# A change to a kernel

A Trainium2 kernel in Tile for eight cores. Each change is traced through the code before it is run; then its result is given, and at the end why.

## The reference

~~~python
import numpy as np
import jax
import jax.numpy as jnp
def _softmax(x, axis=-1):
    return jax.nn.softmax(x, axis=axis)
def _gelu(x):
    return jax.nn.gelu(x, approximate=True)
def _silu(x):
    return jax.nn.silu(x)
def _sigmoid(x):
    return jax.nn.sigmoid(x)
def _layernorm(x, axis=-1, eps=1e-05):
    m = jnp.mean(x, axis=axis, keepdims=True)
    v = jnp.var(x, axis=axis, keepdims=True)
    return (x - m) / jnp.sqrt(v + eps)
def _scatter_add(tgt, idx, src, axis=0):
    return tgt.at[idx].add(src)
def _segment_sum(src, seg, n):
    return jax.ops.segment_sum(src, seg, n)
kernel_name = 'mk_rec_standalone_d1_rec_r8_cd14e1'
def setup_float32(seed: int=0):
    np.random.seed(seed)
    _w = jnp.asarray
    def _rec_inputs():
        import jax
        import jax.numpy as jnp
        _rk = jax.random.key(0)
        r_F = -7.10856e-05 + 0.999911 * jax.random.normal(jax.random.fold_in(_rk, 1), (2048, 64, 128), jnp.float32)
        return r_F
    r_F = _rec_inputs()
    def _L0_rec_setup():
        import jax, jax.numpy as jnp
        import numpy as np
        B, NF, D = (1024, 64, 128)
        key = jax.random.key(0)
        k1, k2, k3, k4 = jax.random.split(key, 4)
        F = jax.random.normal(k1, (B, NF, D), dtype=jnp.float32)
        W = jax.random.normal(k2, (NF, NF, D), dtype=jnp.float32) * 0.05
        K_w = jax.random.normal(k3, (D, D), dtype=jnp.float32) * (1.0 / np.sqrt(D))
        Q_w = jax.random.normal(k4, (D, D), dtype=jnp.float32) * (1.0 / np.sqrt(D))
        return {'F': F, 'W': W, 'K_w': K_w, 'Q_w': Q_w}
    _L0_rec_all = _L0_rec_setup()
    _L0_rec_in = {k: v for k, v in _L0_rec_all.items() if k in ('W', 'K_w', 'Q_w')}
    del _L0_rec_all
    return {'r_F': r_F, 'L0_rec_W': _L0_rec_in['W'], 'L0_rec_K_w': _L0_rec_in['K_w'], 'L0_rec_Q_w': _L0_rec_in['Q_w']}
def reference_float32(r_F, L0_rec_W, L0_rec_K_w, L0_rec_Q_w):
    import jax
    import jax.numpy as jnp
    def _L0_rec_ref(F, W, K_w, Q_w):
        import jax, jax.numpy as jnp
        import numpy as np
        B, NF, D = (1024, 64, 128)
        Kf = jnp.einsum('bjd,ed->bje', F, K_w)
        S = jnp.einsum('bid,bjd->bij', F, Kf)
        out = jnp.einsum('bij,ijd->bid', S, W)
        out = out + jnp.einsum('bid,ed->bie', F, Q_w)
        return out
    y = _L0_rec_ref(r_F, L0_rec_W, L0_rec_K_w, L0_rec_Q_w)
    return y
_drawn_inputs = setup_float32
def setup_float32(seed=0):
    import zlib
    import numpy as np
    out = dict(_drawn_inputs(seed))
    spreads = {}
    factors = {}
    for name, (base, spread) in spreads.items():
        noise = np.random.default_rng([zlib.crc32(name.encode()), seed]).standard_normal(out[name].shape)
        drawn = base * np.exp(spread * noise) if base else spread * noise
        out[name] = jnp.asarray(drawn.astype(out[name].dtype))
    for name, factor in factors.items():
        out[name] = (out[name] * factor).astype(out[name].dtype)
    return out
def setup_inputs():
    return {k: jnp.asarray(v).astype(jnp.bfloat16) for k, v in setup_float32(0).items()}
def reference(**inputs):
    out = reference_float32(**{k: v.astype(jnp.float32) for k, v in inputs.items()})
    return jax.tree.map(lambda v: v.astype(jnp.bfloat16), out)
~~~

## The kernel

This version passes the check below.

~~~python
import contextlib
import numpy as np
from concourse import mybir
import concourse.bass as bass
from concourse.kernels.custom_comms.operand import get_peer_info
from concourse.libnrt import PhysicalAddress
from concourse.replica_groups import logical_to_physical_core_id
from concourse.masks import make_identity
BF = mybir.dt.bfloat16
F32 = mybir.dt.float32
ET = mybir.EngineType
NF, D = 64, 128
ROUNDS = [16] + [32] * 8 + [16]
NE = 3
NR = len(ROUNDS)
EARLY = sum(ROUNDS[:NE])
RU = 4
FBUFS = 2
FIRST = [(0, 0, 0), (0, 0, 1), (0, 2, 0), (0, 0, 4), (0, 1, 1), (0, 1, 4), (0, 2, 1),
         (0, 3, 0), (0, 2, 4), (0, 3, 1), (0, 3, 4), (1, 0, 0),
         (1, 0, 1), (1, 2, 0), (1, 0, 4), (1, 1, 1), (1, 1, 4), (1, 2, 1), (2, 0, 0), (1, 2, 4)]
UNITS = [(r, slice(t, t + 8)) for r, nb in enumerate(ROUNDS) for t in range(0, nb // 2, 8)]
ORDER = [0, 1, 4, 5, 2, 3, 6, 7]
def place(arm):
    return ORDER.index(arm.logical % 8)
def places(r):
    return range(8) if r < NE else sorted(ORDER.index(q) for q in range(1, 5)) if r == NR - 1 else range(1, 8)
def groups(u):
    return [(1, 4), (4, 8)] if u < 9 else [(1, 8)]
def pieces(u):
    t = UNITS[u][1].start
    cuts = {0: [0, 2, 4, 6, 8], 1: [0, 2, 4, 8], 3: [0, 8]}.get(u, [0, 4, 8] if u < 6 else [0, 8])
    return [slice(t + a, t + b) for a, b in zip(cuts, cuts[1:])]
def input_shard_spec():
    return {}
def diag(ap, step, n):
    l = [list(x) for x in ap.ap]
    return bass.AP(ap.tensor, ap.offset, l[:2] + [[step, n]] + l[2:])
def rank_pa(arm, rank):
    logical = arm.logical - arm.logical % 8 + rank
    phys = logical_to_physical_core_id(logical, arm.node_id_4)
    return PhysicalAddress.from_phys(phys, node_id=arm.node_id_4)
def batch0(q, r):
    n = ROUNDS[r]
    if r < NE:
        return 8 * sum(ROUNDS[:r]) + q * n
    if r == NR - 1:
        return 8 * EARLY + (ORDER[q] - 1) * n
    return 8 * EARLY + 4 * ROUNDS[-1] + 7 * sum(ROUNDS[NE:r]) + ((q if r == NE else ORDER[q]) - 1) * n
def rows(x, b0, nb):
    return x[b0:b0 + nb].rearrange("b (h t) d -> (b h) t d", t=nb // 2)
def kernel(tc, ins, outs):
    nc = tc.nc
    F, W, Kw, Qw = ins["r_F"], ins["L0_rec_W"], ins["L0_rec_K_w"], ins["L0_rec_Q_w"]
    out = outs[0]
    with contextlib.ExitStack() as es:
        E = es.enter_context
        const = E(tc.sbuf_pool(name="const", bufs=1))
        opool = E(tc.sbuf_pool(name="opool", bufs=1))
        work = E(tc.sbuf_pool(name="work", bufs=1))
        loads = E(tc.sbuf_pool(name="loads", bufs=1))
        rpool = E(tc.sbuf_pool(name="rpool", bufs=1))
        psum = E(tc.psum_pool(name="psum", bufs=1))
        osb = [opool.tile([128, nb // 2, D], BF, name=f"o{r}") for r, nb in enumerate(ROUNDS)]
        recv = [rpool.tile([128, 7, 8, D], BF, name=f"recv{k}") for k in range(RU)]
        wt = [const.tile([128, 16, D], BF, name=f"wt{k}") for k in range(2)]
        wsh = [const.tile([128, 2, D], BF, name=f"wsh{k}") for k in range(2)]
        ksb = const.tile([128, D], BF, name="ksb")
        qsb = const.tile([128, D], BF, name="qsb")
        qT = const.tile([128, D], BF, name="qT")
        ident = const.tile([128, 128], BF, name="ident")
        warm = const.tile([128, 512], BF, name="warm")
        scr = const.tile([128, 8], BF, name="scr")
        fts = {}
        def f_tile(r):
            T = ROUNDS[r] // 2
            bufs = 1 if T == 8 else FBUFS
            fts[r] = loads.tile([128, T, D], BF, name=f"f{T}", tag=f"f{T}", bufs=bufs)
        for r in range(NE + 1):
            f_tile(r)
        pid = nc.scalar.partition_id()
        lsem = [tc.alloc_semaphore(f"ld{k}") for k in range(2)]
        def load_f(r):
            f_tile(r)
            n = ROUNDS[r]
            with tc.tile_critical(name=f"load{r}", done={(lsem[r % 2], 16): [fts[r]]}):
                nc.scalar.dma_start(
                    out=fts[r][:], in_=rows(F[bass.ds(pid * n + batch0(0, r), n)], 0, n),
                    cond=(pid != 0), cond_hint=True).then_inc(lsem[r % 2], 16)
        E(tc.manual_schedule())
        NU = len(UNITS)
        NC = NU - RU
        NP = sum(len(groups(u)) * len(pieces(u)) for u in range(RU))
        cc = E(tc.collective(replica_groups=[list(range(8))], shared_outs=[x[:] for x in recv] + [x[:] for x in wt],
                             sems=NP + RU + 3, alternate_barrier_sems=True))
        it = iter(cc.sems)
        rs = [[[next(it) for _ in groups(u)] for _ in pieces(u)] for u in range(RU)]
        for u in range(RU, NU):
            rs.append([p[-len(groups(u)):] for p in rs[u - RU][-len(pieces(u)):]])
        cs = [next(it) for _ in range(RU)]
        wsem = [next(it) for _ in range(2)]
        done = next(it)
        nc.gpsimd.dma_start(out=ksb[:], in_=Kw[:, :])
        make_identity(nc, ident[:])
        nc.vector.memset(warm[:], 0.0)
        nc.gpsimd.dma_start(out=qsb[:], in_=Qw[:, :])
        nc.scalar.copy(scr[:], warm[:, 0:8])
        st = {nb: [const.tile([128, 32, 128], BF, name=f"st{nb}_{k}") for k in range(nb // 16)] for nb in (16, 32)}
        nc.vector.memset(st[16][0][:], 0.0)
        nc.gpsimd.memset(st[32][0][:], 0.0)
        def after(x, y):
            tc.add_manual_dep(x.ins, y.ins.name, mybir.DependencyInfo(
                mybir.DependencyClass.Sync, mybir.DependencyReason.DATA))
        for arm in tc.SwitchCoreId([ET.SP], n=128):
            me = arm.logical % 8
            f0, f1 = (rows(F, batch0(place(arm), r), ROUNDS[r]) for r in range(2))
            for h in range(2):
                nc.sync.dma_start(out=fts[0][:, h * 4:h * 4 + 4], in_=f0[:, h * 4:h * 4 + 4])
            for k in range(2):
                for h in range(2):
                    i0 = h * 32 + (me // 2) * 8 + k * 4 + (me % 2) * 2
                    last_shard = nc.sync.dma_start(out=wsh[k][h * 64:h * 64 + 64],
                                                   in_=W[i0:i0 + 2].rearrange("i j d -> j i d"))
                nc.sync.dma_start(out=fts[1][:, k * 8:k * 8 + 8], in_=f1[:, k * 8:k * 8 + 8])
        for k in range(2):
            inc = cc.remote_dma_broadcast_einops(wt[k][:].rearrange("p (r u) d -> p r (u d)", r=8),
                                                 wsh[k][:].rearrange("p u d -> p (u d)"),
                                                 remote_sem=wsem[k], repeat="R p f -> S p R f", local_sem=done)
            cc.wait_inc(wsem[k], inc, acquire=[wt[k][:]])
        nc.gpsimd.memset(st[32][1][:], 0.0)
        def evac(e, o, i):
            return nc.vector.tensor_copy(o, i) if e == 0 else nc.scalar.copy(o, i)
        pw = psum.tile([128, 512], F32, name="pw", tag="o1")
        def filler(n):
            for _ in range(n):
                nc.tensor.matmul(pw[:, 0:128], warm[:, 0:128], warm[:, 0:128], start=True, stop=True)
        ctx, left = {}, {}
        def begin(r):
            nb = ROUNDS[r]
            c = dict(nb=nb, T=nb // 2, nih=128 // nb, A=64 // nb, g={})
            c["ft"] = work.tile([128, nb, 64], BF, name="ft", tag="ft", bufs=3)
            c["ftc"] = c["ft"][:].rearrange("d b i -> d (b i)")
            c["ftf"] = c["ft"][:].rearrange("d b (h t) -> d (b h) t", t=c["T"])
            c["S"] = st[nb][r % len(st[nb])]
            ctx[r] = c
        def TR(r, k, tag=None):
            c = ctx[r]
            if r == 0:
                for h in range(2):
                    p = psum.tile([128, 4, 128], BF, name="pft", tag=f"{('ft', 's')[h]}{k}")
                    for t in range(2):
                        nc.tensor.transpose(p[:, t, :], fts[r][:, k * 4 + h * 2 + t, :], ident[:])
                    t0 = k * 4 + h * 2
                    evac(h, c["ftf"][:, :, t0:t0 + 2].rearrange("d p t -> d t p"), p[:, 0:2])
                return
            p = psum.tile([128, 4, 128], BF, name="pft", tag=tag or f"ft{k % 2}")
            for t in range(4):
                nc.tensor.transpose(p[:, t, :], fts[r][:, k * 4 + t, :], ident[:])
            evac(k % 2, c["ftf"][:, :, k * 4:k * 4 + 4].rearrange("d p t -> d t p"), p[:])
        def G(r, ch, tag=None):
            c = ctx[r]
            c["g"][ch] = g = work.tile([128, 512], BF, name="g", tag=f"g{ch % 2}", bufs=2)
            n = 256 if r == 0 else 512
            for h in range(512 // n):
                pg = psum.tile([128, n], F32, name="pg", tag=f"{('g', 'ft')[ch]}{h}" if r == 0 else tag or f"g{ch % 2}")
                b = ch * 512 + h * n
                nc.tensor.matmul(pg[:], ksb[:], c["ftc"][:, b:b + n], start=True, stop=True)
                evac(ch % 2 if r else h, g[:, h * n:(h + 1) * n], pg[:])
        def SS(r, ch, tag=None):
            c = ctx[r]
            A, T, nih, e, g = c["A"], c["T"], c["nih"], ch % 2, c["g"][ch]
            ps = psum.tile([128, 4, 128], F32, name="ps", tag=tag or f"s{e}")
            for q in range(4):
                b = ch * 512 + q * 128
                nc.tensor.matmul(ps[:, q, :], c["ftc"][:, b:b + 128], g[:, q * 128:q * 128 + 128],
                                 start=(q == 0), stop=(q == 3))
            n = T // (2 if r == 0 else 1)
            for t0 in range(0, T, n):
                for bp in range(2):
                    for ihp in range(2):
                        hs = slice(ihp * 64, ihp * 64 + 64)
                        c0 = bp * 64 + ihp * 32
                        src = ps[bp * 64:bp * 64 + 64, :, c0:c0 + 32].rearrange(
                            "p q (a t) -> p q a t", a=A)[:, :, :, t0:t0 + n]
                        b0 = ch * 8 + bp
                        base = c["S"][hs, t0 * A:(t0 + n) * A:A].rearrange("p t (b h) -> p h b t", h=nih)[
                            :, ihp * A, b0:ch * 8 + 8:2]
                        evac(e, diag(base, 128 + 1, A), src)
        def O(r, k, hs=None):
            c = ctx[r]
            A, T, S = c["A"], c["T"], c["S"]
            n = 2 if r == 0 or (r, k) == (1, 0) else 4
            for h in hs or range(4 // n):
                po = psum.tile([128, n, 128], F32, name="po", tag=f"o{(k + h + (n == 2 and r)) % 2}")
                t0 = k * 4 + h * n
                for t in range(n):
                    nc.tensor.matmul(po[:, t, :], c["ftf"][:, :, t0 + t], qT[:], start=(t == 0), stop=False)
                for t in range(n):
                    for a in range(A):
                        x = a * T + t0 + t
                        nc.tensor.matmul(po[:, t, :], S[:, (t0 + t) * A + a, :],
                                         wt[(x >> 2) & 1][:, (x >> 3) * 4 + (x & 3), :],
                                         start=False, stop=(t == n - 1 and a == A - 1))
                left[r, k, h] = evac(1 if (r, k) == (0, 1) else (k + h) % 2, osb[r][:, t0:t0 + n, :], po[:])
        def C(r):
            return ROUNDS[r] // 8
        def run(items):
            for x in items:
                x[0](*x[1:])
        def load(r):
            if NE < r < NR:
                load_f(r)
        def load_next(r):
            for arm in tc.SwitchCoreId([ET.SP], n=128):
                me = place(arm)
                if me in places(r):
                    src = rows(F, batch0(me, r), ROUNDS[r])
                    n = 8 if me else 16
                    for t in range(0, 16, n):
                        ld = nc.sync.dma_start(out=fts[r][:, t:t + n], in_=src[:, t:t + n])
                        after(ld, left[r - 2, t // 8, 0] if me else last_shard)
        def q_transpose():
            pq = psum.tile([128, 128], BF, name="pq", tag="g0")
            nc.tensor.transpose(pq[:], qsb[:], ident[:])
            nc.scalar.copy(qT[:], pq[:])
        run([(filler, 18), (begin, 0), (TR, 0, 0), (TR, 0, 1), (filler, 6),
             (G, 0, 0), (G, 0, 1), (SS, 0, 0), (q_transpose,), (SS, 0, 1),
             (filler, 2), (begin, 1), (TR, 1, 0), (TR, 1, 1), (O, 0, 0),
             (TR, 1, 2, "g0"), (TR, 1, 3, "g1"), (O, 0, 1, [0]), (load_next, 2),
             (G, 1, 0, "ft0"), (G, 1, 1, "ft1"), (G, 1, 2), (G, 1, 3),
             (SS, 1, 0), (SS, 1, 1), (O, 0, 1, [1]), (SS, 1, 2, "ft0"), (SS, 1, 3, "ft1"),
             (begin, 2), (TR, 2, 0, "g0"), (TR, 2, 1, "g1"), (O, 1, 0), (TR, 2, 2), (TR, 2, 3), (O, 1, 1), (load_next, 3),
             (G, 2, 0), (G, 2, 1), (O, 1, 2), (SS, 2, 0), (SS, 2, 1), (G, 2, 2), (G, 2, 3), (O, 1, 3),
             (SS, 2, 2), (SS, 2, 3), (load, 4), (begin, 3), (TR, 3, 0), (TR, 3, 1), (O, 2, 0), (TR, 3, 2), (TR, 3, 3),
             (O, 2, 1), (G, 3, 0), (G, 3, 1), (begin, 4), (O, 2, 2), (SS, 3, 0), (SS, 3, 1), (G, 3, 2), (G, 3, 3),
             (TR, 4, 0), (TR, 4, 1), (O, 2, 3), (SS, 3, 2), (SS, 3, 3), (TR, 4, 2), (TR, 4, 3), (load, 5)])
        def has(f, r, k):
            if r < NR and k < C(r):
                f(r, k)
        for r in range(3, NR):
            if r + 2 < NR:
                begin(r + 2)
            O(r, 0)
            has(G, r + 1, 0), has(G, r + 1, 1)
            O(r, 1)
            has(O, r, 2)
            has(SS, r + 1, 0), has(SS, r + 1, 1)
            has(O, r, 3)
            has(G, r + 1, 2), has(G, r + 1, 3)
            has(TR, r + 2, 0), has(TR, r + 2, 1)
            has(SS, r + 1, 2), has(SS, r + 1, 3)
            has(TR, r + 2, 2), has(TR, r + 2, 3)
            load(r + 3)
        SP = nc.sync
        def store(r, q0, q1, buf, ts):
            nb, T, n = ROUNDS[r], ROUNDS[r] // 2, q1 - q0
            b0 = batch0(q0, r)
            dst = out[b0:b0 + n * nb].rearrange("(q b) (h t) d -> q (b h) t d", q=n, t=T)
            dst = dst.rearrange("q p t d -> p q t d")[:, :, ts]
            SP.dma_start(out=dst.rearrange("p q t d -> p q (t d)"), in_=buf.rearrange("p q t d -> p q (t d)"))
        for arm in tc.SwitchCoreId([ET.Pool, ET.SP], n=128):
            me = place(arm)
            if me == 0:
                peers = {q: (rank_pa(arm, ORDER[q]), get_peer_info(arm.pa, rank_pa(arm, ORDER[q])).peer_dma_mask)
                         for q in range(1, 8)}
                inc = [0] + [bin(get_peer_info(pa, arm.pa).peer_dma_mask).count("1") for pa, _ in peers.values()]
                cc.wait_entry_barrier(synchronizes=[x[:] for x in recv])
                def arrive(u):
                    r, ts = UNITS[u]
                    for k, p in enumerate(pieces(u)):
                        for (q0, q1), sem in zip(groups(u), rs[u][k]):
                            cc.wait_inc(sem, sum(inc[q] for q in range(q0, q1) if q in places(r)), acquire=[
                                recv[u % RU][:, q0 - 1:q1 - 1, p.start - ts.start:p.stop - ts.start]])
                acks = 0
                for u in range(RU):
                    arrive(u)
                todo = {}
                for u, (r, ts) in enumerate(UNITS):
                    for k, p in enumerate(pieces(u)):
                        for q0, q1 in ([(0, 1)] if r < NE else []) + groups(u):
                            todo[u, k, q0] = (q1, p)
                for u in range(2):
                    todo[u, 0, 0] = (1, slice(0, todo.pop((u, 1, 0))[1].stop))
                order = FIRST + [x for x in todo if x not in FIRST]
                for n, (u, k, q0) in enumerate(order):
                    r, ts = UNITS[u]
                    buf = recv[u % RU]
                    q1, p = todo[u, k, q0]
                    step = max(1, 8 // (p.stop - p.start))
                    for q in range(q0, q1, step):
                        if q not in places(r):
                            continue
                        e = min(q + step, q1)
                        src = buf[:, q - 1:e - 1, p.start - ts.start:p.stop - ts.start] if q else osb[r][:, p].unsqueeze(1)
                        store(r, q, e, src, p)
                    if u in [x[0] for x in order[n + 1:]]:
                        continue
                    if u < NC:
                        for q in places(UNITS[u + RU][0]):
                            if q:
                                pa, m = peers[q]
                                cc.remote_sem_update(cs[u % RU], pid=pa.pnc, routing_id=pa.rid,
                                                     dma_engine_mask=m & -m, release=[buf[:]], local_sem=done)
                                acks += 1
                        arrive(u + RU)
                cc.wait_inc(done, acks + 2 * nc.gpsimd.remote_dma_broadcast_local_sem_inc, block_collective=True)
            else:
                dst = rank_pa(arm, 0)
                m = get_peer_info(arm.pa, dst).peer_dma_mask
                sent = 0
                for u, (r, ts) in enumerate(UNITS):
                    if me not in places(r):
                        continue
                    if u >= RU:
                        cc.wait_inc(cs[u % RU], 1, block_collective=True)
                    for k, p in enumerate(pieces(u)):
                        sem = rs[u][k][[q0 <= me < q1 for q0, q1 in groups(u)].index(True)]
                        cc.remote_dma(recv[u % RU][:, me - 1, p.start - ts.start:p.stop - ts.start], osb[r][:, p],
                                      remote_sem=sem, pid=dst.pnc, routing_id=dst.rid, dma_engine_mask=m, local_sem=done)
                        sent += bin(m).count("1")
                cc.wait_inc(done, sent + 2 * nc.gpsimd.remote_dma_broadcast_local_sem_inc, block_collective=True)
~~~

## The check

Each version is built for the chip and then run in the instruction-level simulator with its race detector on. The run must end, and the outputs must be finite and agree with the reference within bounds. A version can fail by a data race, a semaphore race, a deadlock, NaN or inf, wrong values, a read of memory that it has not written, or a refusal by the build. The simulator fills memory that was never written with NaN and refuses most reads of bytes that still belong to an earlier tile. Tile gives a tile its slot at its first write; tiles of one tag take their slots in the order in which the code first writes them, while other ready work may be reordered; a deadlock over slots is found when the kernel is built.

## Change 1, to the kernel above

~~~diff
--- before.py
+++ after.py
@@ -10,21 +10,21 @@
 F32 = mybir.dt.float32
 ET = mybir.EngineType
 NF, D = 64, 128
-ROUNDS = [16] + [32] * 8 + [16]
+ROUNDS = [16] * 2 + [32] * 8
 NE = 3
 NR = len(ROUNDS)
 EARLY = sum(ROUNDS[:NE])
 RU = 4
 FBUFS = 2
-FIRST = [(0, 0, 0), (0, 0, 1), (0, 2, 0), (0, 0, 4), (0, 1, 1), (0, 1, 4), (0, 2, 1),
-         (0, 3, 0), (0, 2, 4), (0, 3, 1), (0, 3, 4), (1, 0, 0),
-         (1, 0, 1), (1, 2, 0), (1, 0, 4), (1, 1, 1), (1, 1, 4), (1, 2, 1), (2, 0, 0), (1, 2, 4)]
+LAST = 6
+FIRST = [(0, 0, 0), (0, 0, 1), (0, 2, 0), (0, 0, 4), (0, 1, 1), (0, 1, 4), (0, 3, 0), (0, 2, 1), (0, 2, 4),
+         (0, 3, 1), (0, 3, 4), (1, 0, 0), (1, 0, 1), (1, 2, 0), (1, 0, 4), (1, 1, 1), (1, 1, 4), (1, 2, 1), (2, 0, 0), (1, 2, 4)]
 UNITS = [(r, slice(t, t + 8)) for r, nb in enumerate(ROUNDS) for t in range(0, nb // 2, 8)]
 ORDER = [0, 1, 4, 5, 2, 3, 6, 7]
 def place(arm):
     return ORDER.index(arm.logical % 8)
 def places(r):
-    return range(8) if r < NE else sorted(ORDER.index(q) for q in range(1, 5)) if r == NR - 1 else range(1, 8)
+    return range(8) if r < NE else sorted(ORDER.index(q) for q in range(1, LAST + 1)) if r == NR - 1 else range(1, 8)
 def groups(u):
     return [(1, 4), (4, 8)] if u < 9 else [(1, 8)]
 def pieces(u):
@@ -46,7 +46,7 @@
         return 8 * sum(ROUNDS[:r]) + q * n
     if r == NR - 1:
         return 8 * EARLY + (ORDER[q] - 1) * n
-    return 8 * EARLY + 4 * ROUNDS[-1] + 7 * sum(ROUNDS[NE:r]) + ((q if r == NE else ORDER[q]) - 1) * n
+    return 8 * EARLY + LAST * ROUNDS[-1] + 7 * sum(ROUNDS[NE:r]) + ((q if r == NE else ORDER[q]) - 1) * n
 def rows(x, b0, nb):
     return x[b0:b0 + nb].rearrange("b (h t) d -> (b h) t d", t=nb // 2)
 def kernel(tc, ins, outs):
@@ -74,8 +74,7 @@
         fts = {}
         def f_tile(r):
             T = ROUNDS[r] // 2
-            bufs = 1 if T == 8 else FBUFS
-            fts[r] = loads.tile([128, T, D], BF, name=f"f{T}", tag=f"f{T}", bufs=bufs)
+            fts[r] = loads.tile([128, T, D], BF, name=f"f{T}", tag=f"f{T}", bufs=FBUFS)
         for r in range(NE + 1):
             f_tile(r)
         pid = nc.scalar.partition_id()
@@ -88,6 +87,8 @@
                     out=fts[r][:], in_=rows(F[bass.ds(pid * n + batch0(0, r), n)], 0, n),
                     cond=(pid != 0), cond_hint=True).then_inc(lsem[r % 2], 16)
         E(tc.manual_schedule())
+        make_identity(nc, ident[:])
+        nc.gpsimd.dma_start(out=ksb[:], in_=Kw[:, :])
         NU = len(UNITS)
         NC = NU - RU
         NP = sum(len(groups(u)) * len(pieces(u)) for u in range(RU))
@@ -100,13 +101,12 @@
         cs = [next(it) for _ in range(RU)]
         wsem = [next(it) for _ in range(2)]
         done = next(it)
-        nc.gpsimd.dma_start(out=ksb[:], in_=Kw[:, :])
-        make_identity(nc, ident[:])
         nc.vector.memset(warm[:], 0.0)
         nc.gpsimd.dma_start(out=qsb[:], in_=Qw[:, :])
         nc.scalar.copy(scr[:], warm[:, 0:8])
         st = {nb: [const.tile([128, 32, 128], BF, name=f"st{nb}_{k}") for k in range(nb // 16)] for nb in (16, 32)}
         nc.vector.memset(st[16][0][:], 0.0)
+        nc.vector.memset(fts[NE][:], 0.0)
         nc.gpsimd.memset(st[32][0][:], 0.0)
         def after(x, y):
             tc.add_manual_dep(x.ins, y.ins.name, mybir.DependencyInfo(
@@ -121,7 +121,7 @@
                     i0 = h * 32 + (me // 2) * 8 + k * 4 + (me % 2) * 2
                     last_shard = nc.sync.dma_start(out=wsh[k][h * 64:h * 64 + 64],
                                                    in_=W[i0:i0 + 2].rearrange("i j d -> j i d"))
-                nc.sync.dma_start(out=fts[1][:, k * 8:k * 8 + 8], in_=f1[:, k * 8:k * 8 + 8])
+                nc.sync.dma_start(out=fts[1][:, k * 4:k * 4 + 4], in_=f1[:, k * 4:k * 4 + 4])
         for k in range(2):
             inc = cc.remote_dma_broadcast_einops(wt[k][:].rearrange("p (r u) d -> p r (u d)", r=8),
                                                  wsh[k][:].rearrange("p u d -> p (u d)"),
@@ -225,13 +225,12 @@
             nc.scalar.copy(qT[:], pq[:])
         run([(filler, 18), (begin, 0), (TR, 0, 0), (TR, 0, 1), (filler, 6),
              (G, 0, 0), (G, 0, 1), (SS, 0, 0), (q_transpose,), (SS, 0, 1),
-             (filler, 2), (begin, 1), (TR, 1, 0), (TR, 1, 1), (O, 0, 0),
-             (TR, 1, 2, "g0"), (TR, 1, 3, "g1"), (O, 0, 1, [0]), (load_next, 2),
-             (G, 1, 0, "ft0"), (G, 1, 1, "ft1"), (G, 1, 2), (G, 1, 3),
-             (SS, 1, 0), (SS, 1, 1), (O, 0, 1, [1]), (SS, 1, 2, "ft0"), (SS, 1, 3, "ft1"),
-             (begin, 2), (TR, 2, 0, "g0"), (TR, 2, 1, "g1"), (O, 1, 0), (TR, 2, 2), (TR, 2, 3), (O, 1, 1), (load_next, 3),
-             (G, 2, 0), (G, 2, 1), (O, 1, 2), (SS, 2, 0), (SS, 2, 1), (G, 2, 2), (G, 2, 3), (O, 1, 3),
-             (SS, 2, 2), (SS, 2, 3), (load, 4), (begin, 3), (TR, 3, 0), (TR, 3, 1), (O, 2, 0), (TR, 3, 2), (TR, 3, 3),
+             (filler, 2), (begin, 1), (TR, 1, 0), (TR, 1, 1), (O, 0, 0), (O, 0, 1, [0]), (load_next, 2),
+             (G, 1, 0), (O, 0, 1, [1]), (G, 1, 1), (SS, 1, 0), (SS, 1, 1),
+             (begin, 2), (TR, 2, 0), (TR, 2, 1), (O, 1, 0), (TR, 2, 2), (TR, 2, 3), (O, 1, 1), (load_next, 3),
+             (G, 2, 0), (G, 2, 1), (G, 2, 2, "ft0"), (G, 2, 3, "ft1"),
+             (SS, 2, 0), (SS, 2, 1), (SS, 2, 2, "g0"), (SS, 2, 3, "g1"),
+             (load, 4), (begin, 3), (TR, 3, 0), (TR, 3, 1), (O, 2, 0), (TR, 3, 2), (TR, 3, 3),
              (O, 2, 1), (G, 3, 0), (G, 3, 1), (begin, 4), (O, 2, 2), (SS, 3, 0), (SS, 3, 1), (G, 3, 2), (G, 3, 3),
              (TR, 4, 0), (TR, 4, 1), (O, 2, 3), (SS, 3, 2), (SS, 3, 3), (TR, 4, 2), (TR, 4, 3), (load, 5)])
         def has(f, r, k):
~~~

### Trace

**Step 1, the hunks in order.**
- `ROUNDS = [16] * 2 + [32] * 8`: shapes of `osb`, `fts`, `ft`; the choice of `st`; `UNITS`; `EARLY`.
- `LAST = 6` and a swap in `FIRST`: the root's store order, and `places` of the last round.
- `batch0`: `4 * ROUNDS[-1]` becomes `LAST * ROUNDS[-1]`.
- `f_tile`: tag `f8` goes from 1 to 2 slots.
- `make_identity` and the `ksb` load move before the collective.
- `nc.vector.memset(fts[NE][:], 0.0)` is new.
- The `fts[1]` load shrinks to four t per piece.
- The `run` list: rounds 1 and 2 are reordered, with other PSUM tags.

**Step 2, batch cover.** `EARLY` = 16+16+32 = 64, so rounds 0 to 2 cover 0..511.
Round 9 has `n` = 32. `places(9)` takes the indices in `ORDER` of 1..6, which are 1,4,5,2,3,6, sorted to 1..6. `ORDER[q] - 1` over those gives 0,3,4,1,2,5, so 512..703 is covered once.
Round 3 starts at 64*8 + 6*32 = 704. Rounds 3..8 take 224 each, which ends at 704 + 1344 = 2048. The cover is exact.
`load_f(9)` on pid 7 reads 7*32 + (512-32) = 704..735, in bounds and never sent.

**Step 3, units and semaphores.** There are 1+1+16 = 18 units, as before. Units 0 and 1 are rounds 0 and 1; 2,3 are round 2; 4,5 round 3; 16,17 round 9. `NP` = 2*(4+3+2+1) = 20, unchanged.
Can a store of several places hit a layout that is not linear in q? Pieces shorter than 8 exist only for u < 6, that is rounds 0..3. For r < NE the base is `q * n`, and for r == NE it is `q if r == NE`, both linear. Unit 6 (round 4) has one piece of 8, so `step` is 1.
At units 16,17 the group is (1,8). The root sums `inc` over 1..6 and skips q = 7 in the stores. Place 7 skips at `if me not in places(r)`. Acks for those units go only to `places(9)`. Sends, waits and acks match.
A sender's second send on a slot follows its wait on `cs[u % RU]`, and the root acks only after the stores of that buffer, through `release=[buf[:]]`. No second ack can be pending on one `cs`.

**Step 4, `FIRST`.** Every key must be in `todo`. Unit 0 has k 0..3, with (0,1,0) popped into (0,0,0). Unit 1 has k 0..2, with (1,1,0) popped and (1,2,0) kept. (2,0,0) exists because unit 2 is round 2 < NE; it stores `osb[2][:, 0:4]`. No popped key is listed.
(2,0,0) stands before (1,2,4): SP on the root then waits for `O(2,0)`, which needs no later SP work. No cycle results.

**Step 5, `st[16][0]` shared by rounds 0 and 1.** `st[nb][r % len(st[nb])]` gives index 0 for both. Does SS of round 1 overwrite what O of round 0 still reads? The list has `(O, 0, 1, [1])` before `(SS, 1, 0)`, so all reads of round 0 are traced first and Tile orders the write after them. Both rounds have T = 8 and A = 4, so the same positions are written and the zeros stay.
Round 2 uses `st[32][0]` and round 3 `st[32][1]`; both memsets come before any SS of those rounds.

**Step 6, round 1 at width 16.** `C(1)` = 2. TR(1,0) and TR(1,1) read t 0..7 of a tile with T = 8, filled by `k * 4:k * 4 + 4` for k = 0,1. G(1,0..1) cover 1024 columns. O(1,0) takes n = 2 with tags o1 then o0; O(1,1) takes n = 4 with o1.
`load_next(2)` needs `left[0,0,0]` and `left[0,1,0]`, set by O(0,0) and O(0,1,[0]). `load_next(3)` needs `left[1,0,0]` and `left[1,1,0]`, set by O(1,0) and O(1,1). Every key exists when used.

**Step 7, PSUM tags.** G(2,2,"ft0") follows TR(2,2) on ft0, whose evacuation on VectorE was issued earlier. G(2,3,"ft1") follows TR(2,3), evacuated on ScalarE. SS(2,2,"g0") follows G(2,0), and SS(2,3,"g1") follows G(2,1). TR(3,0) takes ft0 after the evacuation of G(2,2); G(3,0) takes g0 after SS(2,2). Each tag has its own bank.
In SBUF, `g0` has two slots for G(2,0) and G(2,2), both live until SS(2,0) and SS(2,2); G(1,0) was released at SS(1,0). No wait points forward.
Within a bank of SS or O only the first matmul has `start`. The other columns find their bits clear and overwrite, as the Trainium skill's page on PSUM states.

**Step 8, `fts` on place 0.** Formerly both `f16` slots were loaded on every core by rounds 1 and 2. Now only round 2 loads on place 0, since `places(3)` excludes it. Does place 0 transpose unwritten bytes in round 3? `nc.vector.memset(fts[NE][:], 0.0)` writes the whole tile on all cores, which closes it. The later DMA on places 1..7 writes the same tile, so Tile orders it after the memset.

**Step 9, slot order of `f16`.** The memset makes `fts[3]` the first writer and `fts[2]` the second. `(load, 4)` comes before TR(3,*). Which slot does `fts[4]` get?
All reads of `fts[2]`, TR(2,0..3), are earlier in the code, so its slot is free by then; `fts[3]` is still unread. An allocator taking from released slots gives that of `fts[2]`, which on place 0 holds loaded finite data.
A strict rotation would pick `fts[3]`'s slot. The load on the ScalarE queue would then wait for TR(3,3), which needs ft1 evacuated by ScalarE behind that load: a cycle. Tile's allocation is described as from a free pool, so the first reading stands, with some doubt.
Load 5 follows TR(3,*) and TR(4,*), so it is free of this.

**Step 10, last rounds.** Round 9 now has C = 4. At r = 7 the loop runs TR(9,0..3), at r = 8 G and SS, at r = 9 O(9,0..3). `load(9)` is issued at r = 6, after TR(8,*). The `ft` tag has three slots, and begin(r+2) at r reuses that of r-1, whose O is done.

**Step 11, moved lines and space.** `ident` and `ksb` are written earlier, still ahead of their readers. `f8` grows by 2 KiB per partition, and the printed tiles total about 155 KiB against some 208 KiB usable.

**Step 12, weighing.** No certain fault was found. The riskiest new access is place 0's read of `fts[3]`, closed by the memset; the remaining risk is the slot given to `fts[4]`, which would show as a deadlock. The forecast is a pass.

Verdict before the run: it passes the check (chance of passing: 73 in 100).

### Result

The version passed the check.

## Why change 1 passed

A near version produced NaN or inf:

~~~text
concourse.bass_interp.WorkerFailure: Worker process crashed during simulation: 1 (exit code 1)
Worker 1 raised bass_rust.NonfiniteError: pft_1960 has 65536 nan elements, 100%
~~~

From that version to this one:

~~~diff
--- before.py
+++ after.py
@@ -107,4 +107,5 @@
         st = {nb: [const.tile([128, 32, 128], BF, name=f"st{nb}_{k}") for k in range(nb // 16)] for nb in (16, 32)}
         nc.vector.memset(st[16][0][:], 0.0)
+        nc.vector.memset(fts[NE][:], 0.0)
         nc.gpsimd.memset(st[32][0][:], 0.0)
         def after(x, y):
~~~

The weakest place is round 3 on place 0. `places(3)` is `range(1, 8)`, so `load_next(3)` issues no load there, yet TR(3, 0..3) run on every core and transpose `fts[3]`.

In the kernel before the change this was harmless. Rounds 1 and 2 both had 16 t, so each of the two `f16` slots was filled by a load on every core, and place 0 transposed old but finite bytes. `ROUNDS = [16] * 2 + [32] * 8` moves round 1 to `f8`. On place 0 only round 2 then loads an `f16` slot, and nothing writes the other.

`nc.vector.memset(fts[NE][:], 0.0)` stands outside every arm, so all cores write the whole tile before TR(3, 0). Place 0's round 3 is never stored or sent, so zeros suffice.

The near version differs by that line alone. Its message names a `pft` tile with 65536 NaN elements, which is 128 * 4 * 128, all of it: the size that one TR of four transposes fills. The simulator fills unwritten memory with NaN, and a transpose carries it into PSUM. The message names neither round nor core, but the added line leaves only round 3 on place 0: it writes `fts[3]` alone, TR(3, 0..3) are the first reads of those bytes, and `load_next(3)` fills the tile on places 1 to 7. How "Worker 1" maps to a core is not printed.

The rule comes from the check's text and the code.

On a chip. No chip run of this version is shown, and a pass in the simulator leaves that open.

The trace in hindsight. The forecast was right. Step 8 decided it: it asked whether place 0 transposes unwritten bytes in round 3 and closed that with the memset, the very line the near version lacks. The recount agrees: `EARLY` = 64, 704 + 1344 = 2048, 18 units, `NP` = 20, and about 155 KiB of printed tiles.

Step 9 rested on a guess about whether `fts[4]` receives the released slot or the next one in rotation; the pass settles that the build found no deadlock there, though the slot chosen is not printed.

To carry over. When a change moves a round to another pool tag, list for each core which loads still write every slot of the old tag. A core that skips a load but still runs the transposes needs another first write where no earlier load has filled the slot.
